# A change to a kernel

A Trainium2 kernel in Tile. Each change is traced through the code before it is run; then its result is given, and at the end why.

## The inputs

From the reference program:

~~~python
kernel_name = 'mk_gnn_preln_d2_gnn_r8_20d13c'
~~~

The reference program's inputs, by name, type and shape:

~~~text
x: float32 [1250, 512]
src: int32 [20000]
dst: int32 [20000]
L0_gnn_norm1_g: float32 [512]
L0_gnn_norm1_b: float32 [512]
L0_gnn_norm2_g: float32 [512]
L0_gnn_norm2_b: float32 [512]
L0_gnn_W_conv: float32 [512, 512]
L0_gnn_b_conv: float32 [512]
L0_gnn_Wq: float32 [512, 512]
L0_gnn_Wk: float32 [512, 512]
L0_gnn_Wv: float32 [512, 512]
L0_gnn_Wo: float32 [512, 512]
L0_gnn_proj: float32 [256, 64]
L1_gnn_eps: float32 []
L1_gnn_W1: float32 [512, 1024]
L1_gnn_b1: float32 [1024]
L1_gnn_g1: float32 [1024]
L1_gnn_be1: float32 [1024]
L1_gnn_W2: float32 [1024, 512]
L1_gnn_b2: float32 [512]
L1_gnn_g2: float32 [512]
L1_gnn_be2: float32 [512]
~~~

## The kernel

This version passes the check below. Parts that the changes do not touch are left out, as marked.

~~~python
import itertools
from contextlib import ExitStack
from types import SimpleNamespace
import concourse.bass as bass
import concourse.tile as tile
from concourse import bass_isa, mybir
from concourse.bass import ds
from concourse.masks import make_identity
from concourse._compat import with_exitstack
F32 = mybir.dt.float32
F16 = mybir.dt.float16
F32R = mybir.dt.float32r
# ... lines 13 to 16 left out
AX = mybir.AxisListType
PSUM = bass.MemoryType.PSUM
N, D, E = 1250, 512, 20000
HID = 2 * D
KD = D // 128
KH = HID // 128
TOK = 256
HEADS, DH, M = 8, 64, 256
NSPLIT = [(0, 417), (417, 417), (834, 416)]
ESPLIT = [(0, 418), (418, 416), (834, 416)]
# ... lines 27 to 29 left out
S = 128
NJ = -(-N // S)
ROWS = [min(S, N - j * S) for j in range(NJ)]
NT = TOK // 128
TG = 10
NGR = N // TG
# ... lines 36 to 46 left out
HN = 626
NH = HN // 2
P = 125
NB = N // P
NG, NC = 20, 8
W = 128
NW = -(-N // W)
NP = N + W
@with_exitstack
def sorted_graph(ctx: ExitStack, tc: tile.TileContext, ed, x, n1g, n1b, n2g, n2b, wconv, bconv,
                 wq, wk, wv, wo, proj, eps, w1, b1, g1, be1, w2, b2, g2, be2, out):
    nc = tc.nc
    const = ctx.enter_context(tc.tile_pool(name="const", bufs=1))
    nat = ctx.enter_context(tc.tile_pool(name="nat", bufs=1))
    tmp = ctx.enter_context(tc.tile_pool(name="tmp", bufs=2))
    ident, epsc = ed.ident, ed.epsc
    order = tc.keep_in_program_order
# ... lines 64 to 68 left out
    def layernorm_relu(s, groups, d, done):
        mv = tmp.tile([S, NJ, 2], F32, name="ln_mv")
        rs = tmp.tile([S, NJ], F32, name="ln_rs")
        nb = tmp.tile([S, NJ], F32, name="ln_nb")
        nc.gpsimd.memset(mv, 1.0)
        for js in groups:
            for j in js:
                st = tmp.tile([S, 6], F32, name="ln_st")
                nc.vector.bn_stats(st[:ROWS[j]], s[:ROWS[j], j, :])
                nc.vector.bn_aggr(mv[:ROWS[j], j, :], st[:ROWS[j]])
            g = slice(js[0], js[-1] + 1)
            nc.scalar.activation(rs[:, g], mv[:, g, 1], AF.Sqrt, bias=epsc, scale=1.0)
            nc.vector.reciprocal(rs[:, g], rs[:, g])
            nc.vector.scalar_tensor_tensor(nb[:, g], mv[:, g, 0], -1.0, rs[:, g], op0=ALU.mult, op1=ALU.mult)
            for j in js:
                n = ROWS[j]
                t = d(j)
                nc.scalar.activation(t[:n], s[:n, j, :], AF.Relu, bias=nb[:n, j:j + 1], scale=rs[:n, j:j + 1])
                done(j, t)
    def halves(hi, lo, t):
        nc.scalar.copy(hi, t)
        nc.vector.tensor_tensor(lo, t, hi.bitcast(F32), ALU.subtract)
    def keep_up(n, ps):
        for _ in range(n):
# ... lines 93 to 96 left out
    def affine(sb, st, g, b, shift=None):
        mv = tmp.tile([128, 2], F32, name="mv")
        r = tmp.tile([128, 2], F32, name="r")
        nc.vector.bn_aggr(mv, st.rearrange("p i s -> p (i s)"))
        nc.scalar.activation(r[:, 0:1], mv[:, 1:2], AF.Sqrt, bias=epsc, scale=1.0)
# ... lines 102 to 105 left out
        nc.vector.tensor_tensor(sb[:, 0:1], r[:, 0:1], vT[:, g:g + 1], ALU.mult)
        nc.vector.scalar_tensor_tensor(sb[:, 1:2], mv[:, 0:1], r[:, 1:2], vT[:, b:b + 1], op0=ALU.mult, op1=ALU.add)
    hT = nat.tile([128, KD, N], F32, name="hT", tag="T")
    wide = ctx.enter_context(ExitStack())
    adjp = wide.enter_context(tc.tile_pool(name="adj", bufs=1, side="right"))
    adj = adjp.tile([S, NJ, N], F32R, name="adj")
    hip = wide.enter_context(tc.tile_pool(name="hi", bufs=1, side="right"))
    x1 = hip.tile([S, NJ, D], F32, name="x1", tag="hi")
    att = wide.enter_context(ExitStack())
    ap1 = att.enter_context(tc.tile_pool(name="att", bufs=1))
    ap2 = att.enter_context(tc.tile_pool(name="att2", bufs=2))
    mm = att.enter_context(tc.tile_pool(name="mm", bufs=4, space=PSUM))
    sc = att.enter_context(tc.tile_pool(name="scores", bufs=1, space=PSUM))
    ohp = att.enter_context(tc.tile_pool(name="onehot", bufs=2))
# ... lines 120 to 131 left out
    wvt = weight(wv, "v", ap2, "w", bufs=1)
    vectors = dict(n1g=n1g, n1b=n1b, n2g=n2g, n2b=n2b, bconv=bconv, b1=b1, g1=g1, be1=be1, b2=b2, g2=g2, be2=be2)
    rows = sum(v.shape[0] // 128 for v in vectors.values())
    vec = edge.tile([rows, 128], F32, name="vec")
    vT = const.tile([128, rows], F32, name="vT")
    negT = const.tile([128, rows], F32, name="negT")
    col, at, r = {}, {}, 0
    for name, v in vectors.items():
        k = v.shape[0] // 128
        nc.sync.dma_start(vec[r:r + k, :], v.rearrange("(m p) -> m p", p=128))
# ... lines 142 to 152 stand in the diff
    def onehots(bt, parts=(BG,)):
        op = ohp.tile([128, BG, S, 2], F16, name="op")
        ok = ohp.tile([128, BG, NJ * TG, 2], F16, name="ok")
        q = 0
        for n in parts:
            qs = slice(q, q + n)
            for t, keys, iota in ((op, prow, ed.iop), (ok, kcol, ed.iok)):
                shape = [128, n, iota.shape[1], 2]
                i = nc.vector.tensor_tensor(t[:, qs], iota.unsqueeze(1).to_broadcast(shape),
                                            keys[:, bt, qs].unsqueeze(2).to_broadcast(shape), ALU.is_equal)
                if len(parts) > 1:
# ... lines 164 to 166 left out
    def count(bt, op, ok):
        acc = accp.tile([S, NJ, TB], F32, name="acc", tag="acc")
        for q in range(BG):
            for i in range(2):
                nc.tensor.matmul(acc[:, :, q * TG:(q + 1) * TG], op[:, q, :, i],
                                 ok[:, q, :, i].rearrange("p (j t) -> p j t", t=TG),
                                 start=(q == 0 and i == 0), stop=(q == BG - 1 and i == 1), skip_group_check=True)
        nc.scalar.copy(adj[:, :, bt * TB:(bt + 1) * TB], acc)
    def transposed(j, t):
        n = ROWS[j]
        ps = mm.tile([128, KD, S], F32, name="mm")
        for f in range(KD):
            nc.tensor.transpose(ps[:, f, :n], t[:n, f * 128:(f + 1) * 128], ident[:n, :n])
        nc.scalar.copy(hT[:, :, j * S:j * S + n], ps[:, :, :n])
    def nodes(js):
        layernorm_relu(x1, [js], lambda j: tmp.tile([S, D], F32, name="hn", tag="row"), transposed)
    def first_nodes():
        for j in range(NT):
            transposed(j, ed.x0[:, j, :])
# ... lines 186 to 200 stand in the diff
            else:
# ... lines 202 to 215 stand in the diff
        for a in range(2):
            order(nc.tensor.matmul(ps[:, a, :M], tT[a * 64:a * 64 + 64, b, t * 128:(t + 1) * 128],
                                   projT[a * 64:a * 64 + 64, :], start=True, stop=True))
        return ps[:, :, :M]
    projT = ap1.tile([128, M], F32, name="projT")
    kf = ap1.tile([128, NT, HEADS, M], F32, name="kf")
    kmx = ap1.tile([128, NT, HEADS], F32, name="kmx")
    pairs = [(t, b) for t in range(NT) for b in range(KD)]
    gc = ap1.tile([128, 2, KD], F32, name="gc")
    gst = ap1.tile([128, KD, len(ESPLIT), 6], F32, name="gst")
    steps = [(f, i) for f in range(KD) for i in range(len(ESPLIT))]
    xns = {}
    def normed(j, engine):
        n = ROWS[j]
        xn = ap2.tile([128, KD, S], F32, name="xn")
        for f in range(KD):
            src, gain, shift = hT[:, f, j * S:j * S + n], gc[:, 0, f:f + 1], gc[:, 1, f:f + 1]
            if engine is nc.scalar:
                nc.scalar.activation(xn[:, f, :n], src, AF.Identity, bias=shift, scale=gain)
# ... lines 235 to 237 left out
    def beside():
        first_nodes()
        ps = mm.tile([128, M], F32, name="mm")
        for c in range(2):
            nc.tensor.transpose(ps[:, c * 128:(c + 1) * 128], pr[:, c].rearrange("p i d -> p (i d)"), ident)
        nc.scalar.copy(projT, ps)
        yield
        keys = features(ed.wk, "k")
        try:
            for j in itertools.count(NT - 2, 2):
                next(keys)
                if NT <= j < NJ:
                    nodes([j, j + 1])
                yield
        except StopIteration as end:
            kT, kdg = end.value
        wqt = ed.wk
        nc.sync.dma_start(wqt, wq.rearrange("(k p) n -> p k n", p=128))
        ps = mm.tile([128, rows], F32, name="mm")
        nc.tensor.transpose(ps, vec, ident[:rows, :rows])
        nc.scalar.copy(vT, ps)
        nc.scalar.mul(negT, vT, -1.0)
        def stats(n):
            for f, i in itertools.islice(todo_stats, n):
# ... lines 262 to 267 stand in the diff
            nc.scalar.copy(kf[:, t, o:o + 2, :], ps)
            order(nc.vector.tensor_reduce(kmx[:, t, o:o + 2], ps, AX.X, ALU.max))
            if b == 0:
                pv = mm.tile([128, D], F32, name="mm")
# ... lines 272 to 297 stand in the diff
        nc.scalar.activation(gc[:, 0, :], gmv[:, :, 1], AF.Sqrt, bias=epsc, scale=1.0)
        nc.vector.reciprocal(gc[:, 0, :], gc[:, 0, :])
# ... lines 300 to 305 stand in the diff
        def exponentials(n):
            for t, o in itertools.islice(todo, n):
                nc.scalar.activation(kf[:, t, o, :], kf[:, t, o, :], AF.Exp, bias=kb[:, t, o:o + 1], scale=1.0)
                if o % quads == quads - 1:
                    hs = slice(o + 1 - quads, o + 1)
# ... lines 311 to 326 stand in the diff
        ps = accp.tile([S, D], F32, name="hw", tag="acc")
        for f in range(KD):
            order(nc.tensor.matmul(ps[:n], xn[:, f, :n], wct[:, f, :], start=(f == 0), stop=(f == KD - 1)))
        halves(hi[:n, j, :], lo[:n, j, :], ps[:n])
    qT = []
    rest = beside()
    nbt = N // TB
    ready = [onehots(0, (2, 3))]
    def batch(bt):
        if bt + 1 < nbt:
            ready.append(onehots(bt + 1, (BG,) if bt else (2, 3)))
        count(bt, *ready.pop(0))
    batches = iter(range(nbt))
# ... lines 340 to 355 stand in the diff
    DB = -(-NGR // DG)
    deg = ap1.tile([128, DB], F32, name="deg")
    dram = att.enter_context(tc.tile_pool(name="dram", bufs=1, space=bass.MemoryType.DRAM))
    row = dram.tile([1, N], F32, name="row")
    nc.gpsimd.memset(deg, 1.0)
    def degrees(b0, n):
        if b0 == 0:
            nc.vector.scalar_tensor_tensor(dist, ed.js, -float(JK), ed.kcol, op0=ALU.mult, op1=ALU.add)
        g0 = b0 * DG
        g1 = min(g0 + n * DG, NGR)
        shape = [128, g1 - g0, TG, 2]
        oh = tmp.tile(shape, F16, name="oh", tag="row")
        nc.vector.tensor_tensor(oh, ed.iok[:, :TG, :].unsqueeze(1).to_broadcast(shape),
                                dist[:, g0:g1].unsqueeze(2).to_broadcast(shape), ALU.is_equal)
        ps = mm.tile([128, n], F32, name="mm")
        for b in range(n):
            h0, h1 = b * DG, min((b + 1) * DG, g1 - g0)
            w = (h1 - h0) * TG
            for i in range(2):
                nc.tensor.matmul(ps[:w, b:b + 1], oh[:, h0:h1, :, i].rearrange("p g t -> p (g t)"), ed.ones[:, :1],
                                 start=(i == 0), stop=(i == 1), skip_group_check=True)
# ... lines 377 to 383 left out
        if b0 + n == DB:
            nc.vector.reciprocal(deg, deg)
            full, some = DG * TG, NGR // DG
            end = full * some
            nc.sync.dma_start(row[0, :end].rearrange("(k p) -> p k", p=full), deg[:full, :some])
            nc.sync.dma_start(row[0, end:].rearrange("(k p) -> p k", k=1), deg[:N - end, some:])
            nc.sync.dma_start(rdeg, row[:, :].to_broadcast([128, N]))
    kv = ap1.tile([128, 2, HEADS, DH + 1], F32, name="kv")
    ao = ap1.tile([128, NT, HEADS, DH], F32, name="ao")
    qfs, qfTs = {}, {}
    keps = ap1.tile([128, 1], F32, name="keps")
    nc.gpsimd.memset(keps, KEPS * M ** 0.5)
    def keyvalue(mb, q4):
        ps = mm.tile([128, 4, DH + 1], F32, name="mm")
# ... lines 398 to 404 left out
    def query(n):
        t, b = pairs[n]
        ps = scores(qT, t, b)
        o = 2 * b
        qb = ap2.tile([128, 2], F32, name="qb")
        nc.vector.tensor_reduce(qb, ps, AX.X, ALU.max)
        nc.vector.scalar_tensor_tensor(qb, qb, -1.0, qdg[:, t, o:o + 2], op0=ALU.mult, op1=ALU.subtract)
        qf = qfs[n] = ap2.tile([128, 2, M], F32, name="qf")
        for i in range(2):
            nc.scalar.activation(qf[:, i, :], ps[:, i, :], AF.Exp, bias=qb[:, i:i + 1], scale=1.0)
    def turn(n):
        pT = mm.tile([128, 2, 2, 128], F32, name="mm")
        for i in range(2):
            for mb in range(2):
                nc.tensor.transpose(pT[:, i, mb, :], qfs[n][:, i, mb * 128:(mb + 1) * 128], ident)
        qfTs[n] = ap2.tile([128, 2, 2, 128], F32, name="qfT")
        nc.scalar.activation(qfTs[n], pT, AF.Identity, bias=keps, scale=1.0)
    def attend(n):
        t, b = pairs[n]
        pa = mm.tile([128, 2, DH + 1], F32, name="mm")
# ... lines 425 to 429 left out
        z = ap2.tile([128, 2], F32, name="z")
        nc.vector.tensor_scalar(z, pa[:, :, DH], KEPS * M ** 0.5, None, op0=ALU.add)
        nc.vector.reciprocal(z, z)
        nc.vector.tensor_tensor(ao[:, t, 2 * b:2 * b + 2, :], pa[:, :, :DH], z.unsqueeze(2).to_broadcast([128, 2, DH]),
                                ALU.mult)
    wot = weight(wo, "o", ap2, "w", bufs=1)
    for i in range(len(pairs) + 2):
        if i < len(pairs):
            query(i)
        if i < 2:
            keyvalue(0, i)
            keyvalue(1, i)
        else:
            product(i)
        if 2 <= i < 5:
            degrees(4 * (i - 2), min(4, DB - 4 * (i - 2)))
# ... lines 446 to 452 stand in the diff
    assert not list(batches)
    aT = ap1.tile([128, KD, TOK], F32, name="aT", tag="tT")
    for f in range(KD):
        ps = mm.tile([128, TOK], F32, name="mm")
        for t in range(NT):
            nc.tensor.transpose(ps[:, t * 128:(t + 1) * 128],
                                ao[:, t, 2 * f:2 * f + 2, :].rearrange("p h d -> p (h d)"), ident)
        nc.scalar.copy(aT[:, f, :], ps)
    for b in range(KD):
        ps = mm.tile([128, TOK], F32, name="mm")
        for f in range(KD):
            nc.tensor.matmul(ps, wot[:, f, b * 128:(b + 1) * 128], aT[:, f, :], start=(f == 0), stop=(f == KD - 1))
        end = ap2.tile([128, 1], F32, name="end")
        bias = col["bconv"][:, b:b + 1]
        nc.scalar.activation(end, ps[:, TOK - 1:], AF.Identity, bias=bias, scale=1.0)
        nc.vector.scalar_tensor_tensor(hT[:, b, :TOK], hT[:, b, :TOK], bias, ps, op0=ALU.add, op1=ALU.add)
        nc.scalar.activation(hT[:, b, TOK:], hT[:, b, TOK:], AF.Identity, bias=end, scale=1.0)
    att.close()
    p2 = ctx.enter_context(tc.tile_pool(name="p2", bufs=1, reuse_waits="tile"))
    mm = ctx.enter_context(tc.tile_pool(name="mm2", bufs=8, space=PSUM, reuse_waits="tile"))
    banks = [mm.tile([128, 512], F32, name="mm") for _ in range(4 + len(ESPLIT))]
# ... lines 474 to 476 left out
    def add_rows(f):
        fs = slice(f * 128, (f + 1) * 128)
        for j0 in range(0, NJ, 4):
            js = range(j0, min(j0 + 4, NJ))
            ps = mm.tile([S, 4, 128], F32, name="mm")
            for j in js:
                nc.tensor.transpose(ps[:ROWS[j], j - j0, :], hT[:, f, j * S:j * S + ROWS[j]], ident)
            whole = [j for j in js if ROWS[j] == S]
            nc.vector.tensor_tensor(xs[:, j0:j0 + len(whole), fs], xs[:, j0:j0 + len(whole), fs],
                                    ps[:, :len(whole), :], ALU.add)
            for j in js:
                if j not in whole:
                    n = ROWS[j]
                    nc.vector.tensor_tensor(xs[:n, j, fs], xs[:n, j, fs], ps[:n, j - j0, :], ALU.add)
# ... lines 491 to 493 left out
    def early(js, part=0, cols=slice(0, HALF)):
        for j in js:
            nc.vector.bn_stats(st2[:ROWS[j], j, part, :], xs[:ROWS[j], j, cols])
    for f in range(KD):
        fs = slice(f * 128, (f + 1) * 128)
        st = tmp.tile([128, 3, 6], F32, name="st")
        for i, (n0, n) in enumerate(BSPLIT if f == KD - 1 else ESPLIT):
            c = slice(n0, n0 + n)
            ps = banks.pop(0)[:, :n] if banks else mm.tile([128, n], F32, name="mm")
            for part in (hi, lo):
                if part is lo and i == 1 and f > 0:
                    add_rows(f - 1)
                for j, k in enumerate(ROWS):
                    nc.tensor.matmul(ps, part[:k, j, fs], adj[:k, j, c],
# ... lines 508 to 517 left out
            if f == KD - 1 and i == 1:
                early(range(THIRDS), 1, slice(HALF, HALF + 128))
        sb = tmp.tile([128, 2], F32, name="sb")
        affine(sb, st, at["n2g"] + f, at["n2b"] + f)
        if f < KD - 1:
            nc.scalar.activation(hT[:, f, :], hT[:, f, :], AF.Identity, bias=sb[:, 1:2], scale=sb[:, 0:1])
    for n0, n in ((0, 128), (128, 384), (1024, 226)):
        nc.scalar.activation(hT[:, f, n0:n0 + n], hT[:, f, n0:n0 + n], AF.Identity, bias=sb[:, 1:2], scale=sb[:, 0:1])
    nc.vector.tensor_scalar(hT[:, f, 512:1024], hT[:, f, 512:1024], sb[:, 0:1], sb[:, 1:2], op0=ALU.mult, op1=ALU.add)
    e1 = tmp.tile([S, 1], F32, name="e1")
# ... lines 528 to 534 left out
    nc.gpsimd.tensor_tensor(left1[1, 0], left1[0, 0], left1[1, 0], ALU.subtract)
# ... lines 536 to 538 left out
    zT = nat.tile([128, KD, 2 * HN], F32, name="zT", tag="T")
    nc.gpsimd.memset(zT[:, :, N:], 0.0)
    mv = tmp.tile([S, NJ, 2], F32, name="ln_mv")
    rs = tmp.tile([S, NJ], F32, name="ln_rs")
    nb = tmp.tile([S, NJ], F32, name="ln_nb")
    nc.gpsimd.memset(mv, 1.0)
    idle = mm.tile([128, 512], F32, name="mm")
    keep_up(13, idle)
    groups = ((0,), (1,), (2,), (3,), (4, 5), (6, 7, 8, 9))
    turned = {}
    for g in groups:
        ps = mm.tile([S, 4, 128], F32, name="mm")
        for i, j in enumerate(g):
            n = ROWS[j]
            nc.tensor.transpose(ps[:n, i, :], hT[:, f, j * S:j * S + n], ident)
            turned[j] = ps[:n, i, :]
        if g[0] == 0 or g[-1] == NJ - 1:
            keep_up(4 if g[0] else 1, idle)
    def joined(j):
        n = ROWS[j]
        order(nc.vector.tensor_tensor(xs[:n, j, fs], xs[:n, j, fs], turned[j], ALU.add))
# ... lines 560 to 563 left out
    def root(g):
        w = slice(g[0], g[-1] + 1)
        nc.scalar.activation(rs[:, w], mv[:, w, 1], AF.Sqrt, bias=epsc, scale=1.0)
    def lows(j):
        n = ROWS[j]
        order(nc.vector.tensor_tensor(lo[:n, j, :], h2[:n, j, :], hi[:n, j, :].bitcast(F32), ALU.subtract))
    def quick(j, meanwhile):
        d = tmp.tile([S, D], F32, name="d", tag="row")
        order(nc.vector.tensor_scalar(d, xs[:, j, :], mv[:, j, 0:1], 0.0, op0=ALU.subtract, op1=ALU.max))
        order(nc.vector.reciprocal(rs[:, j:j + 1], rs[:, j:j + 1]))
        order(nc.vector.tensor_scalar(hi[:, j, :], d, rs[:, j:j + 1], None, op0=ALU.mult))
        nc.scalar.activation(h2[:, j, :], d, AF.Copy, scale=rs[:, j:j + 1])
        meanwhile()
    def first():
        joined(1)
# ... lines 579 to 581 left out
    def second():
        joined(2)
# ... lines 584 to 586 left out
    joined(0)
# ... lines 588 to 591 left out
    for g, after in zip(groups[2:], groups[3:] + ((),)):
        w = slice(g[0], g[-1] + 1)
        order(nc.vector.reciprocal(rs[:, w], rs[:, w]))
        order(nc.vector.scalar_tensor_tensor(nb[:, w], mv[:, w, 0], -1.0, rs[:, w], op0=ALU.mult, op1=ALU.mult))
        for j in g:
            n = ROWS[j]
            for t in (hi, h2):
                nc.scalar.activation(t[:n, j, :], xs[:n, j, :], AF.Relu, bias=nb[:n, j:j + 1], scale=rs[:n, j:j + 1])
        for j in after:
            joined(j)
# ... lines 602 to 606 left out
    def turn_rows(t, ps):
# ... lines 608 to 610 left out
        ps = mm.tile([128, KD, S], F32, name="mm")
        for f in range(KD):
            nc.tensor.transpose(ps[:, f, :n], z[:n, f * 128:(f + 1) * 128], ident[:n, :n])
        nc.scalar.copy(zT[:, :, t * S:t * S + n], ps[:, :, :n])
    def add_sources(t, j, ps, parts):
        n, k = ROWS[t], ROWS[j]
        for part in parts:
            nc.tensor.matmul(ps[:n], adj[:k, j, t * S:t * S + n], part[:k, j, :],
                             start=(part is hi and j == 0), stop=(part is lo and j == NJ - 1))
    gate = tmp.tile([128, 1], F32, name="gate")
    sums = {t: mm.tile([S, D], F32, name="mm") for t in range(6)}
# ... lines 622 to 626 left out
        sums[t] = mm.tile([S, D], F32, name="mm")
# ... lines 628 to 644 left out
    def sums_right(engine, r, t1, t2, t3):
        add(engine, t3, r[1, 1], r[1, 0], ALU.subtract)
        add(engine, t2, t3, r[0, 0], ALU.add)
        add(engine, t1, r[1, 0], r[0, 0], ALU.subtract)
    class Dense:
        def __init__(self, ops, m, half, out, b):
            self.ops, self.m, self.half, self.out, self.b = ops, m, half, out, b
            self.A, self.B = ([mm.tile([128, NH], F32, name="mm") for _ in range(2)] for _ in range(2))
            self.st = [tmp.tile([128, 4, 6], F32, name=f"st{i}", bufs=4) for i in range(2)]
            self.kept = {}
        def multiply(self, p, ks=None, halves=(0, 1)):
# ... lines 656 to 658 left out
            for i in halves:
                for k in range(n) if ks is None else ks:
                    order(nc.tensor.matmul(banks[i], left[:, k, m * 128:(m + 1) * 128],
                                           right[:, k, i * NH:(i + 1) * NH],
                                           start=(p in (1, 2, 5) and k == 0), stop=(k == n - 1), skip_group_check=True))
        def part(self, i, j, c):
            f, n0 = self.m + i * self.half, j * HN + c * NH
            n = min(NH, N - n0)
            return self.out[:, f, n0:n0 + NH], col[self.b][:, f:f + 1], self.st[i][:, 2 * j + c, :], \
                self.out[:, f, n0:n0 + n]
        def keep(self, p, i):
            t = self.kept[p] = p4.tile([128, 2, NH], F32, name="kept", bufs=4)
            for c in range(2):
                nc.scalar.activation(t[:, c, :], self.A[c], AF.Identity, bias=self.part(i, 0, c)[1], scale=1.0)
        def join(self, i, j, p):
# ... lines 674 to 676 left out
            self.stats(i, j)
        def stats(self, i, j):
            for c in range(2):
                _, _, st, whole = self.part(i, j, c)
                order(nc.vector.bn_stats(st, whole))
        def after(self, p):
# ... lines 683 to 693 left out
            elif p == 4:
                for c in range(2):
                    self.evict(c)
                self.stats(1, 0)
        def evict(self, c):
            o, b, _, _ = self.part(1, 0, c)
            nc.scalar.activation(o, self.A[c], AF.Identity, bias=b, scale=1.0)
        def measure(self, c):
            order(nc.vector.bn_stats(self.part(1, 0, c)[2], self.A[c]))
        def norm(self, i, g, be, shift=None):
            sb = tmp.tile([128, 2], F32, name="sb4", bufs=4)
            f = self.m + i * self.half
            affine(sb, self.st[i], at[g] + f, at[be] + f, shift)
            return f, sb
    w2t = weight(w2, "w2", p4, "w2")
    left2 = quarters(w2t)
    hid = p4.tile([128, KH, 2 * HN], F32, name="hid")
    s2, s4 = (p4.tile([128, KD // 2, HID // 2], F32, name=f"s{i}") for i in (2, 4))
    add(nc.gpsimd, s2, s1, left1[0, 0], ALU.subtract)
    add(nc.gpsimd, s4, left1[0, 1], s2, ALU.subtract)
    tz = p4.tile([128, 3, KD // 2, HN], F32, name="tz", tag="tz")
# ... lines 715 to 717 left out
    th = p2.tile([128, 2, KH // 2, HN], F32, name="th", tag="h2")
    def relu(d, i):
        f, sb = d.norm(i, "g1", "be1")
        nc.scalar.activation(hid[:, f, :], hid[:, f, :], AF.Relu, bias=sb[:, 1:2], scale=sb[:, 0:1])
    sw = None
    later = []
    for m0 in (0, 2):
        d = {c: Dense(ops1, m, KH // 2, hid, "b1") for c, m in zip("ab", (m0, m0 + 1))}
        for p, c in ((1, "a"), (2, "a"), (1, "b"), (2, "b"), (6, "a"), (6, "b"), (5, "a"), (5, "b"), (7, "a"), (7, "b"),
# ... lines 727 to 729 left out
            if late and p == 2:
# ... lines 731 to 733 left out
                add(nc.vector, tz[:, 2], r[0, 1], tz[:, 0], ALU.subtract)
            if p == 4:
                relu(d[c], 1)
            if m0 and (p, c) == (4, "b"):
                sw = p4.tile([128, 3, KH // 2, D // 2], F32, name="sw", tag="tz")
                add(nc.vector, sw[:, 0], left2[1, 0], left2[1, 1], ALU.add)
                add(nc.vector, sw[:, 1], sw[:, 0], left2[0, 0], ALU.subtract)
# ... lines 741 to 746 left out
                    while later:
                        sums_right(*later.pop(0))
    add(nc.vector, left2[1, 0], left2[0, 0], left2[1, 0], ALU.subtract)
    add(nc.vector, sw[:, 2], left2[0, 1], sw[:, 1], ALU.subtract)
    def apply(o, sb):
        for i, (n0, n) in enumerate(BSPLIT):
            c = o[:, n0:n0 + n]
            if i == 1:
                nc.scalar.activation(c, c, AF.Identity, bias=sb[:, 1:2], scale=sb[:, 0:1])
# ... lines 756 to 764 stand in the diff
            j0 = n0 // S
            js = range(j0, -(-(n0 + n) // S))
            ps = spare[next(place)]
# ... lines 768 to 773 stand in the diff
            order(nc.vector.scalar_tensor_tensor(xs[:, w, fs], ps[:, :len(whole), :], 0.0, xs[:, w, fs],
                                                 op0=ALU.max, op1=ALU.add))
            queue = nc.scalar if f == KD - 1 and i == 1 else nc.sync
            queue.dma_start(out[j0 * S:(j0 + len(whole)) * S, fs].rearrange("(j p) d -> p j d", p=S), xs[:, w, fs])
            for j in js:
                if j not in whole:
                    k = ROWS[j]
                    order(nc.vector.scalar_tensor_tensor(xs[:k, j, fs], ps[:k, j - j0, :], 0.0, xs[:k, j, fs],
                                                         op0=ALU.max, op1=ALU.add))
                    queue = nc.scalar if f == KD - 1 else nc.sync
                    queue.dma_start(out[j * S:j * S + k, fs], xs[:k, j, fs])
    o = nat.tile([128, KD, 2 * HN], F32, name="o", tag="T")
# ... lines 786 to 791 left out
                d.multiply(p, ks)
            if ks != ready:
                d.after(1)
                d.after(2)
    for k in range(KH // 2):
        add(nc.vector, rh[0, 1][:, k, :], rh[0, 1][:, k, :], th[:, 0, k, :], ALU.subtract)
    def take(d, p):
        d.multiply(p)
        d.after(p)
# ... lines 801 to 816 stand in the diff
    pieces(0, (0, 1, 2))
    order(nc.vector.tensor_scalar(b.st[1][:, 2:, 1::3], b.st[1][:, 2:, 1::3], col["b2"][:, 3:4], None, op0=ALU.subtract))
    take(b, 3)
    normed_rows(b, 0)
    b.multiply(4, halves=(0,))
    b.evict(0)
# ... lines 823 to 840 stand in the diff
    nc = tc.nc
    const = ctx.enter_context(tc.tile_pool(name="const", bufs=1))
    nat = ctx.enter_context(tc.tile_pool(name="nat", bufs=1))
    tmp = ctx.enter_context(tc.tile_pool(name="tmp", bufs=2))
    stat = ctx.enter_context(tc.tile_pool(name="stat", bufs=2, space=PSUM))
    ident = ed.ident
    ones = const.tile([128, 128], F32)
    nc.vector.memset(ones, 1.0)
    epsc = ed.epsc
    def row(v, name, pool=const):
# ... lines 851 to 861 left out
    def layernorm_relu(s, d):
        st = tmp.tile([P, NB, 6], F32, name="ln_st")
        mv = tmp.tile([P, NB, 2], F32, name="ln_mv")
        rs = tmp.tile([P, NB], F32, name="ln_rs")
        for j in range(NB):
            nc.vector.bn_stats(st[:, j, :], s[:, j, :])
            nc.vector.bn_aggr(mv[:, j, :], st[:, j, :])
            nc.scalar.activation(rs[:, j:j + 1], mv[:, j, 1:2], AF.Sqrt, bias=epsc[:P], scale=1.0)
            nc.vector.reciprocal(rs[:, j:j + 1], rs[:, j:j + 1])
            nc.vector.tensor_scalar(d[:, j, :], s[:, j, :], mv[:, j, 0:1], rs[:, j:j + 1],
                                    op0=ALU.subtract, op1=ALU.mult)
            nc.scalar.activation(d[:, j, :], d[:, j, :], AF.Relu)
    def batchnorm_stats(t, g, in_place):
# ... lines 875 to 877 left out
        nc.scalar.activation(mu, mu, AF.Copy, scale=1.0 / N)
        s = stat.tile([P, D], F32, name="stat")
        for j in range(NB):
            c = t[:, j, :] if in_place else tmp.tile([P, D], F32, name="c", tag="row")
            nc.vector.tensor_tensor(c, t[:, j, :], mu, ALU.subtract)
            sq = tmp.tile([P, D], F32, name="sq")
            nc.scalar.activation(sq, c, AF.Square)
            nc.tensor.matmul(s, ones[:P, :P], sq, start=(j == 0), stop=(j == NB - 1))
        sd = tmp.tile([P, D], F32, name="bn_sd", bufs=1)
        nc.scalar.activation(sd, s, AF.Sqrt, bias=epsc[:P], scale=1.0 / N)
# ... lines 888 to 896 left out
    g1r, b1r = row(n1g, "g1r"), row(n1b, "b1r")
    p1 = wide.enter_context(ExitStack())
    edge = p1.enter_context(tc.tile_pool(name="edge", bufs=1))
    ohp = p1.enter_context(tc.tile_pool(name="onehot", bufs=3))
    mm = p1.enter_context(tc.tile_pool(name="mm", bufs=3, space=PSUM))
    iot = edge.tile([P, N], F16, name="iot")
# ... lines 903 to 906 left out
    with tc.tile_pool(name="prep", bufs=1) as prep:
# ... lines 908 to 914 left out
        nc.gpsimd.iota(iot, pattern=[[1, N]], base=0, channel_multiplier=0,
# ... lines 916 to 921 left out
        for t, name in zip(raw, ("dst", "src")):
            f = prep.tile([NG, NC, P], F32, name=f"{name}_f")
            nc.vector.tensor_copy(f.rearrange("g k p -> g (k p)"), t)
            ps = mm.tile([P, NC, NG], F32, name="mm")
            for k in range(NC):
                nc.tensor.transpose(ps[:, k, :], f[:, k, :], ident[:NG, :NG])
# ... lines 928 to 932 left out
        nc.vector.tensor_reduce(rng[:, 0:1], flat[0], AX.XY, ALU.min)
        nc.vector.tensor_reduce(rng[:, 1:2], flat[0], AX.XY, ALU.max)
        diag = prep.tile([NG, 2, NG], F32, name="rdiag")
        for i in range(2):
            nc.vector.tensor_scalar(diag[:, i, :], ident[:NG, :NG], rng[:, i:i + 1], None, op0=ALU.mult)
        ps = mm.tile([P, 2, NG], F32, name="mm")
# ... lines 939 to 942 left out
        nc.vector.tensor_tensor(win, woff, lim[:, 0:1, :].to_broadcast([P, NW, NG]), ALU.add)
        nc.vector.tensor_scalar(win, win, float(N), None, op0=ALU.min)
        nc.vector.tensor_copy(base, win[0:1].rearrange("p w g -> p (w g)"))
        nc.vector.tensor_copy(ends[:, 0], cols[1])
        for w in range(NW):
            nc.vector.tensor_tensor(table[:, w, :, 1, :], cols[0],
                                    win[:, w, :].unsqueeze(2).to_broadcast([P, NG, NC]), ALU.subtract)
# ... lines 950 to 952 left out
        nc.vector.tensor_tensor(span, lim[0:1, 1, :], lim[0:1, 0, :], ALU.subtract)
        widest = prep.tile([1, 1], F32, name="widest")
        nc.vector.tensor_reduce(widest, span, AX.X, ALU.max)
# ... lines 956 to 959 left out
    def count_edges(accp, s, d, b):
        acc = accp.tile([P, 12 * W], F32, name="acc")
        for k in range(NC):
            oh = ohp.tile([P, N + W], F16, name="oh")
            nc.vector.tensor_scalar(oh[:, :N], iot, s[:, k:k + 1], None, op0=ALU.is_equal)
            nc.vector.tensor_scalar(oh[:, N:], iot[:, :W], d[:, k:k + 1], None, op0=ALU.is_equal)
            for j in range(NB):
                nc.tensor.matmul(acc[:, j * W:(j + 1) * W], oh[:, j * P:(j + 1) * P], oh[:, N:],
                                 start=(k == 0 and j % 4 == 0), stop=(k == NC - 1),
                                 skip_group_check=True)
# ... lines 970 to 972 left out
    with tc.tile_pool(name="acc", bufs=1, space=PSUM) as accp:
        for g in range(NG):
            b = nc.vector.value_load(base[0:1, g:g + 1], min_val=0, max_val=N)
            count_edges(accp, ends[:, 0, g, :], ends[:, 1, g, :], b)
    mu, gain = batchnorm_stats(h, g1r, in_place=False)
    att = p1.enter_context(ExitStack())
    ap1 = att.enter_context(tc.tile_pool(name="att", bufs=1))
    ap2 = att.enter_context(tc.tile_pool(name="att2", bufs=2))
    sc = att.enter_context(tc.tile_pool(name="scores", bufs=3, space=PSUM))
    NT = TOK // 128
    hT = ap1.tile([128, KD, TOK], F32, name="hT")
    for f in range(KD):
        ps = mm.tile([128, TOK], F32, name="mm")
        for j in range(-(-TOK // P)):
            n = min(P, TOK - j * P)
            nc.tensor.transpose(ps[:, j * P:j * P + n], h[:n, j, f * 128:(f + 1) * 128], ident[:n, :n])
        nc.scalar.copy(hT[:, f, :], ps)
    pr = ap1.tile([128, 2, 2, DH], F32, name="pr")
    for i in range(2):
        nc.sync.dma_start(pr[:, :, i, :], proj.rearrange("(c p) d -> p c d", p=128))
    projT = ap1.tile([128, M], F32, name="projT")
    ps = mm.tile([128, M], F32, name="mm")
    for c in range(2):
        nc.tensor.transpose(ps[:, c * 128:(c + 1) * 128], pr[:, c].rearrange("p i d -> p (i d)"), ident)
    nc.scalar.copy(projT, ps)
    half = ap1.tile([128, 2], F32, name="half")
    nc.vector.memset(half, 0.0)
    nc.vector.memset(half[0:64, 0:1], 0.5)
    nc.vector.memset(half[64:128, 1:2], 0.5)
    def at(head):
        return (head % 2) * KD + head // 2
    def features(w, name):
        wt = shared(w)
        tT = ap1.tile([128, KD, TOK], F32, name=f"{name}T", tag="tT")
        dg = ap1.tile([128, NT, HEADS], F32, name=f"{name}_dg")
        for b in range(KD):
            ps = mm.tile([128, TOK], F32, name="mm")
            for k in range(KD):
                nc.tensor.matmul(ps, wt[:, k, b * 128:(b + 1) * 128], hT[:, k, :],
                                 start=(k == 0), stop=(k == KD - 1))
            nc.scalar.activation(tT[:, b, :], ps, AF.Copy, scale=DH ** -0.25)
        ps = mm.tile([128, NT, KD, 2], F32, name="mm")
        for b in range(KD):
            sq = ap2.tile([128, TOK], F32, name="sq")
            nc.scalar.activation(sq, tT[:, b, :], AF.Square)
            for t in range(NT):
                nc.tensor.matmul(ps[:, t, b, :], sq[:, t * 128:(t + 1) * 128], half, start=True, stop=True)
        for t in range(NT):
            nc.vector.tensor_copy(dg[:, t, :].rearrange("p (a b) -> p a b", a=2),
                                  ps[:, t].rearrange("p b a -> p a b"))
        def scores(t, a, bb):
            ps = sc.tile([128, 2, M], F32, name="sc")
            for i in range(2):
                nc.tensor.matmul(ps[:, i, :], tT[a * 64:a * 64 + 64, 2 * bb + i, t * 128:(t + 1) * 128],
                                 projT[a * 64:a * 64 + 64, :], start=True, stop=True)
            return ps
        return dg, scores
    kdg, kscores = features(wk, "k")
    kf = ap1.tile([128, NT, HEADS, M], F32, name="kf")
    kmx = ap1.tile([128, NT, HEADS], F32, name="kmx")
    for t in range(NT):
        for a in range(2):
            for bb in range(2):
# ... lines 1036 to 1038 left out
                nc.vector.tensor_reduce(kmx[:, t, o:o + 2], kf[:, t, o:o + 2, :], AX.X, ALU.max)
    km1 = ap1.tile([128, HEADS], F32, name="km1")
    nc.vector.tensor_tensor(km1, kmx[:, 0, :], kmx[:, 1, :], ALU.max)
    kmall = ap1.tile([128, HEADS], F32, name="kmall")
    nc.gpsimd.partition_all_reduce(kmall, km1, 128, bass_isa.ReduceOp.max)
    kb = ap1.tile([128, NT, HEADS], F32, name="kb")
    for t in range(NT):
        nc.vector.scalar_tensor_tensor(kb[:, t, :], kmall, -1.0, kdg[:, t, :], op0=ALU.mult, op1=ALU.subtract)
        for o in range(HEADS):
            nc.scalar.activation(kf[:, t, o, :], kf[:, t, o, :], AF.Exp, bias=kb[:, t, o:o + 1], scale=1.0)
        nc.vector.tensor_scalar(kf[:, t], kf[:, t], M ** -0.5, KEPS, op0=ALU.mult, op1=ALU.add)
    wt = shared(wv)
    va = ap1.tile([128, NT, HEADS, DH + 1], F32, name="va")
    nc.gpsimd.memset(va, 1.0)
    for t in range(NT):
        ps = mm.tile([128, D], F32, name="mm")
# ... lines 1055 to 1058 left out
    kv = ap1.tile([128, 2, HEADS, DH + 1], F32, name="kv")
    for mb in range(2):
        for q4 in range(2):
            ps = mm.tile([128, 4, DH + 1], F32, name="mm")
# ... lines 1063 to 1068 left out
    qdg, qscores = features(wq, "q")
    ao = ap1.tile([128, NT, HEADS, DH], F32, name="ao")
    for t in range(NT):
        for a in range(2):
            for bb in range(2):
                ps = qscores(t, a, bb)
                o = a * KD + 2 * bb
                qb = ap2.tile([128, 2], F32, name="qb")
                nc.vector.tensor_reduce(qb, ps, AX.X, ALU.max)
                nc.vector.scalar_tensor_tensor(qb, qb, -1.0, qdg[:, t, o:o + 2], op0=ALU.mult, op1=ALU.subtract)
                qf = ap2.tile([128, 2, M], F32, name="qf")
                for i in range(2):
                    nc.scalar.activation(qf[:, i, :], ps[:, i, :], AF.Exp, bias=qb[:, i:i + 1], scale=1.0)
                nc.vector.tensor_scalar(qf, qf, M ** -0.5, KEPS, op0=ALU.mult, op1=ALU.add)
                pT = mm.tile([128, 2, 2, 128], F32, name="mm")
                for i in range(2):
                    for mb in range(2):
                        nc.tensor.transpose(pT[:, i, mb, :], qf[:, i, mb * 128:(mb + 1) * 128], ident)
                qT = ap2.tile([128, 2, 2, 128], F32, name="qfT")
                nc.scalar.copy(qT, pT)
                pa = mm.tile([128, 2, DH + 1], F32, name="mm")
# ... lines 1090 to 1094 left out
                z = ap2.tile([128, 2], F32, name="z")
# ... lines 1096 to 1101 left out
    LAST = TOK - 1
    aT = ap1.tile([128, KD, LAST + P], F32, name="aT")
    for f in range(KD):
        ps = mm.tile([128, TOK], F32, name="mm")
        for t in range(NT):
            nc.tensor.transpose(ps[:, t * 128:(t + 1) * 128],
                                ao[:, t, 2 * f:2 * f + 2, :].rearrange("p h d -> p (h d)"), ident)
        nc.scalar.copy(aT[:, f, :TOK], ps)
        nc.vector.tensor_copy(aT[:, f, TOK:], aT[:, f, LAST:TOK].to_broadcast([128, P - 1]))
    mixed = -(-TOK // P)
    for j in range(mixed + 1):
        c = j * P if j < mixed else LAST
        ps = mm.tile([P, D], F32, name="mm")
# ... lines 1115 to 1118 left out
    todo = nc.values_load(last[0:1, 0:1], min_val=NG, max_val=NG * NW)
    pairs = table.rearrange("p w g s k -> p (w g) s k")
    with tc.tile_pool(name="acc2", bufs=1, space=PSUM) as accp, tc.For_i(NG, todo, 1) as i:
        e = edge.tile([P, 1, 2, NC], F32, name="e")
        nc.vector.tensor_copy(e, pairs[:, ds(i, 1)])
        b = nc.vector.value_load(base[0:1, ds(i, 1)], min_val=0, max_val=N)
# ... lines 1125 to 1127 left out
    mm = ctx.enter_context(tc.tile_pool(name="mm2", bufs=6, space=PSUM))
# ... lines 1129 to 1132 left out
    bcr, g2r, b2r = row(bconv, "bcr", cp), row(n2g, "g2r", cp), row(n2b, "b2r", cp)
    xn = p2.tile([P, NB, D], F32, name="xn", tag="nat")
    for j in range(NB):
        nc.vector.tensor_tensor(xn[:, j, :], h[:, j, :], mu, ALU.subtract)
# ... lines 1137 to 1144 left out
    for n0, n in NSPLIT:
        ps = mm.tile([128, n], F32, name="mm")
# ... lines 1147 to 1152 left out
                ps = mm.tile([128, n], F32, name="mm")
# ... lines 1154 to 1160 left out
        ps = mm.tile([P, D], F32, name="mm")
# ... lines 1162 to 1190 left out
    ps = mm.tile([128, 3 * KH], F32, name="mm")
# ... lines 1192 to 1197 left out
        for i, (n0, n) in enumerate(NSPLIT):
            ps = mm.tile([128, n], F32, name="mm")
# ... lines 1200 to 1214 left out
        ps = mm.tile([P, D], F32, name="mm")
# ... lines 1216 to 1225 left out
def tile_gnn(ctx: ExitStack, tc: tile.TileContext, x, src, dst, *rest):
    nc = tc.nc
    pre = ctx.enter_context(tc.tile_pool(name="pre", bufs=1))
    ed = SimpleNamespace()
    order = tc.keep_in_program_order
    ed.ident = pre.tile([128, 128], F32, name="ident")
# ... lines 1232 to 1242 left out
    with tc.tile_pool(name="raw", bufs=1) as raw, tc.tile_pool(name="rawp", bufs=1, space=PSUM, side="right") as rawp:
# ... lines 1244 to 1280 left out
        make_identity(nc, ed.ident, nomemset=True)
# ... lines 1282 to 1322 left out
        order(nc.tensor.matmul(wps, wrong, one, start=True, stop=True))
# ... lines 1324 to 1326 left out
        for kind in range(2):
            order(nc.tensor.matmul(keys[kind], ed.ones[0:1, :], lead[:, kind], start=True, stop=False,
                                   skip_group_check=True))
# ... lines 1330 to 1369 left out
        order(nc.vector.scalar_tensor_tensor(ed.kcol, ed.js, float(JK), dist, op0=ALU.mult, op1=ALU.add))
# ... lines 1371 to 1400 left out
~~~

## The check

Each version is built for the chip and then run in the instruction-level simulator with its race detector on. The run must end, and the outputs must be finite and agree with the reference within bounds. A version can fail by a data race, a semaphore race, a deadlock, NaN or inf, wrong values, a read of memory that it has not written, or a refusal by the build. The simulator fills memory that was never written with NaN and refuses most reads of bytes that still belong to an earlier tile. Tile gives a tile its slot at its first write; tiles of one tag take their slots in the order in which the code first writes them, while other ready work may be reordered; a deadlock over slots is found when the kernel is built.

## Change 1, to the kernel above

~~~diff
--- before.py
+++ after.py
@@ -142,11 +142,11 @@
         col[name], at[name] = vT[:, r:r + k], r
         r += k
     wct = weight(wconv, "wconv", ap1, "wconv")
-    half = ap1.tile([128, KD, HEADS], F32, name="half")
+    QUAD = 128 // KD
+    half = ap1.tile([128, QUAD], F32, name="half")
     nc.gpsimd.memset(half, 0.0)
-    for b in range(KD):
-        for a in range(2):
-            nc.gpsimd.memset(half[a * 64:a * 64 + 64, b, 2 * b + a:2 * b + a + 1], 0.5)
+    for a in range(2):
+        nc.gpsimd.memset(half[a * 64:a * 64 + 64, a:a + 1], 0.5)
     va = ap1.tile([128, NT, HEADS, DH + 1], F32, name="va")
     nc.gpsimd.memset(va, 1.0)
     prow, kcol = (t.rearrange("p (b q) i -> p b q i", q=BG) for t in (ed.prow, ed.kcol))
@@ -186,15 +186,13 @@
     def features(wt, name):
         tT = ap1.tile([128, KD, TOK], F32, name=f"{name}T", tag="tT")
         dg = ap1.tile([128, NT, HEADS], F32, name=f"{name}_dg")
-        pd = mm.tile([HEADS, TOK], F32, name="mm")
+        squares = ap2.tile([128, KD, TOK], F32, name="sq", bufs=1)
         for b in range(KD):
             ps = mm.tile([128, TOK], F32, name="mm")
             for k in range(KD):
                 order(nc.tensor.matmul(ps, wt[:, k, b * 128:(b + 1) * 128], hT[:, k, :TOK],
                                        start=(k == 0), stop=(k == KD - 1)))
-            if b:
-                nc.tensor.matmul(pd, half[:, b - 1, :], sq, start=(b == 1), stop=False)
-            sq = ap2.tile([128, TOK], F32, name="sq")
+            sq = squares[:, b, :]
             if name == "k":
                 nc.scalar.activation(tT[:, b, :], ps, AF.Copy, scale=DH ** -0.25)
                 nc.scalar.activation(sq, tT[:, b, :], AF.Square)
@@ -202,14 +200,17 @@
                 nc.vector.tensor_scalar(tT[:, b, :], ps, DH ** -0.25, None, op0=ALU.mult)
                 nc.vector.tensor_tensor(sq, tT[:, b, :], tT[:, b, :], ALU.mult)
             yield
-        nc.tensor.matmul(pd, half[:, KD - 1, :], sq, start=False, stop=True)
-        d8 = ap2.tile([HEADS, TOK], F32, name="d8", tag="sq")
+        pd = mm.tile([128, TOK], F32, name="mm")
+        for b in range(KD):
+            order(nc.tensor.matmul(pd[b * QUAD:(b + 1) * QUAD], half, squares[:, b, :], start=True, stop=True,
+                                   skip_group_check=True))
+        d8 = tmp.tile([128, TOK], F32, name="d8", tag="row")
         nc.scalar.copy(d8, pd)
         yield
-        ps = mm.tile([128, NT, HEADS], F32, name="mm")
+        ps = mm.tile([128, NT, KD, QUAD], F32, name="mm")
         for t in range(NT):
-            nc.tensor.transpose(ps[:, t, :], d8[:, t * 128:(t + 1) * 128], ident[:HEADS, :HEADS])
-        nc.vector.tensor_copy(dg, ps)
+            nc.tensor.transpose(ps[:, t], d8[:, t * 128:(t + 1) * 128], ident)
+        nc.vector.tensor_copy(dg.rearrange("p t (b a) -> p t b a", a=2), ps[:, :, :, :2])
         return tT, dg
     def scores(tT, t, b):
         ps = sc.tile([128, 2, 512], F32, name="sc")
@@ -262,6 +263,7 @@
                 n0, w = ESPLIT[i]
                 nc.vector.bn_stats(gst[:, f, i, :], hT[:, f, n0:n0 + w])
         todo_stats = iter(steps)
+        queries = features(wqt, "q")
         for n, (t, b) in enumerate(pairs):
             ps = scores(kT, t, b)
             o = 2 * b
@@ -272,26 +274,11 @@
             order(nc.tensor.matmul(pv, hT[:, b, t * 128:(t + 1) * 128], wvt[:, b, :], start=(b == 0), stop=(b == KD - 1)))
             if b == KD - 1:
                 nc.scalar.copy(va[:, t, :, :DH], pv.rearrange("p (h d) -> p h d", d=DH))
-            if n in (4, 6):
+            if n % 2:
+                next(queries)
+            if n < 6:
                 stats(2)
             yield
-        km1 = ap1.tile([128, HEADS], F32, name="km1")
-        nc.vector.tensor_tensor(km1, kmx[:, 0, :], kmx[:, 1, :], ALU.max)
-        queries = features(wqt, "q")
-        next(queries)
-        stats(3)
-        ps = mm.tile([HEADS, 128], F32, name="mm")
-        nc.tensor.transpose(ps, km1, ident)
-        km8 = ap1.tile([HEADS, 1], F32, name="km8")
-        nc.vector.tensor_reduce(km8, ps, AX.X, ALU.max)
-        yield
-        next(queries)
-        kmall = mm.tile([128, HEADS], F32, name="mm")
-        nc.tensor.matmul(kmall, km8.to_broadcast([HEADS, 128]), ident[:HEADS, :HEADS], start=True, stop=True)
-        kb = ap1.tile([128, NT, HEADS], F32, name="kb")
-        for t in range(NT):
-            nc.vector.scalar_tensor_tensor(kb[:, t, :], kmall, -1.0, kdg[:, t, :], op0=ALU.mult, op1=ALU.subtract)
-        stats(len(steps))
         gmv = ap1.tile([128, KD, 2], F32, name="gmv")
         for f in range(KD):
             nc.vector.bn_aggr(gmv[:, f, :], gst[:, f].rearrange("p i s -> p (i s)"))
@@ -300,6 +287,18 @@
         nc.vector.tensor_tensor(gc[:, 0, :], gc[:, 0, :], col["n1g"], ALU.mult)
         nc.vector.tensor_tensor(gc[:, 1, :], gmv[:, :, 0], gc[:, 0, :], ALU.mult)
         nc.vector.tensor_tensor(gc[:, 1, :], col["n1b"], gc[:, 1, :], ALU.subtract)
+        km1 = ap1.tile([128, HEADS], F32, name="km1")
+        nc.vector.tensor_tensor(km1, kmx[:, 0, :], kmx[:, 1, :], ALU.max)
+        ps = mm.tile([HEADS, 128], F32, name="mm")
+        nc.tensor.transpose(ps, km1, ident)
+        km8 = ap1.tile([HEADS, 1], F32, name="km8")
+        nc.vector.tensor_reduce(km8, ps, AX.X, ALU.max)
+        next(queries)
+        kmall = mm.tile([128, HEADS], F32, name="mm")
+        nc.tensor.matmul(kmall, km8.to_broadcast([HEADS, 128]), ident[:HEADS, :HEADS], start=True, stop=True)
+        kb = ap1.tile([128, NT, HEADS], F32, name="kb")
+        for t in range(NT):
+            nc.vector.scalar_tensor_tensor(kb[:, t, :], kmall, -1.0, kdg[:, t, :], op0=ALU.mult, op1=ALU.subtract)
         yield
         quads = HEADS // 2
         todo = iter([(t, q * quads + o) for q in range(2) for t in range(NT) for o in range(quads)])
@@ -311,16 +310,15 @@
                     nc.vector.tensor_scalar(kf[:, t, hs], kf[:, t, hs], M ** -0.5, KEPS, op0=ALU.mult, op1=ALU.add)
         for n in range(2):
             xns[n] = normed(n, nc.vector)
+        for n in range(2):
+            exponentials(4)
+            product(n)
+            yield
+        exponentials(NT * HEADS)
         try:
-            for n in itertools.count():
-                next(queries)
-                exponentials(4)
-                if 1 <= n <= 2:
-                    product(n - 1)
-                yield
+            next(queries)
         except StopIteration as end:
             qT[:] = end.value
-        exponentials(NT * HEADS)
     def product(j):
         n = ROWS[j]
         xn = normed(j, nc.scalar) if j not in xns else xns[j]
@@ -340,16 +338,15 @@
     def some(n):
         for bt in itertools.islice(batches, n):
             batch(bt)
-    for n in (0, 0, 1, 1, 1, 0, 1, 1, 1, 1, 1, 1, 0, 1, 1, 0):
+    for n in (0, 1, 1, 0, 0, 0, 1, 0, 1, 0, 1, 0, 1, 1, 1):
         some(n)
         next(rest)
     build.close()
     lop = wide.enter_context(tc.tile_pool(name="lo", bufs=1, side="right", reuse_waits="tile"))
     hi = hip.tile([S, NJ, D], F32R, name="hi", tag="hi")
     lo = lop.tile([S, NJ, D], F32R, name="lo", tag="lo")
-    some(1)
     for _ in rest:
-        pass
+        some(1)
     rdeg = ed.wk.rearrange("p k n -> p (k n)")[:, :N]
     dist = ap1.tile([128, NGR, 2], I16, name="dist")
     DG = 128 // TG
@@ -446,7 +443,7 @@
         some(1)
         if 1 <= i <= len(pairs):
             turn(i - 1)
-        if i in (3, 5, 7):
+        if i in (0, 1, 3, 5, 7):
             some(1)
         if i >= 2:
             attend(i - 2)
@@ -756,9 +753,8 @@
             else:
                 order(nc.vector.tensor_scalar(c, c, sb[:, 0:1], sb[:, 1:2], op0=ALU.mult, op1=ALU.add))
     spare = []
-    place = itertools.cycle(range(4))
-    def pieces(f, parts):
-        fs = slice(f * 128, (f + 1) * 128)
+    place = iter([0, 1, 2, 3, 0, 1, 2, 3, 0, 1, 2, 4])
+    def turned(f, parts):
         todo = []
         for i in parts:
             n0, n = BSPLIT[i]
@@ -768,6 +764,11 @@
             for j in js:
                 order(nc.tensor.transpose(ps[:ROWS[j], j - j0, :], o[:, f, j * S:j * S + ROWS[j]], ident))
             todo.append((i, js, ps))
+        return todo
+    def pieces(f, parts):
+        joined(f, turned(f, parts))
+    def joined(f, todo):
+        fs = slice(f * 128, (f + 1) * 128)
         for i, js, ps in todo:
             j0, whole = js[0], [j for j in js if ROWS[j] == S]
             w = slice(j0, j0 + len(whole))
@@ -801,16 +802,16 @@
     def normed_rows(d, i):
         f, sb = d.norm(i, "g2", "be2")
         apply(o[:, f], sb)
-    def room():
-        spare.extend(mm.tile([S, 4, 128], F32, name="mm") for _ in range(2))
+    def room(n):
+        spare.extend(mm.tile([S, 4, 128], F32, name="mm") for _ in range(n))
     for d, p in ((a, 6), (a, 5), (a, 7), (b, 6), (a, 4)):
         take(d, p)
     normed_rows(a, 1)
-    room()
+    room(2)
     take(b, 5)
     pieces(2, (0, 1))
     take(a, 3)
-    room()
+    room(2)
     normed_rows(a, 0)
     pieces(2, (2,))
     take(b, 7)
@@ -823,18 +824,22 @@
     b.measure(0)
     last = KH // 2 - 1
     b.multiply(4, range(last), (1,))
-    pieces(1, (0, 1, 2))
+    room(1)
+    rows1 = turned(1, (0, 1, 2))
+    joined(1, rows1[:2])
     b.multiply(4, [last], (1,))
     b.measure(1)
     bias = col["b2"][:, 3:4]
     f, sb = b.norm(1, "g2", "be2", bias)
     end = tmp.tile([128, 1], F32, name="end")
-    nc.vector.scalar_tensor_tensor(end, bias, sb[:, 0:1], sb[:, 1:2], op0=ALU.mult, op1=ALU.add)
-    for n0, n in ((0, NH), (HN, N - HN)):
+    nc.scalar.activation(end, bias, AF.Identity, bias=sb[:, 1:2], scale=sb[:, 0:1])
+    for n0, n in ((HN, N - HN), (0, NH)):
         c = o[:, f, n0:n0 + n]
         order(nc.vector.tensor_scalar(c, c, sb[:, 0:1], sb[:, 1:2], op0=ALU.mult, op1=ALU.add))
     nc.scalar.activation(o[:, f, NH:HN], b.A[1], AF.Identity, bias=end, scale=sb[:, 0:1])
-    pieces(3, (0, 1, 2))
+    rows3 = turned(3, (2, 0, 1))
+    joined(1, rows1[2:])
+    joined(3, rows3)
 @with_exitstack
 def any_graph(ctx: ExitStack, tc: tile.TileContext, ed, x, src, dst, n1g, n1b, n2g, n2b, wconv, bconv,
              wq, wk, wv, wo, proj, eps, w1, b1, g1, be1, w2, b2, g2, be2, out):
~~~

### Trace

**Step 1. Hunks in order.**
- `half` becomes `[128, QUAD]` with QUAD = 32, one block for every b.
- `features`: `squares` `[128, KD, TOK]` in `ap2`, tag "sq", bufs=1. `pd` is a full 128-partition `mm` tile, four matmuls into 32-partition slices. `d8` moves to `tmp` tag "row". The transposes are 128×128 into `[128, NT, KD, QUAD]`.
- `queries` is created before the pairs loop and advanced on odd n. `stats(2)` runs for n < 6.
- The km1/km8/kmall/kb block moves after the gc block. The closing loop is rewritten.
- The batch counts change: the tuple, `for _ in rest`, and `i in (0, 1, 3, 5, 7)`.
- `pieces` splits into `turned` and `joined`. `place` is a 12-entry iterator; `room(n)` makes a fifth spare. `end` moves to ScalarE, and the last normalisation is reordered.

**Step 2. The half matrix and pd.** Does the head index survive? Column a of `half` is 0.5 on rows a*64..a*64+63 and the other 30 columns are zero. `pd[b * QUAD:(b + 1) * QUAD]` therefore has row 32b+a equal to half the square sum of head 2b+a. After the transpose, `ps[token, t, b, a]` holds it, and `ps[:, :, :, :2]` is `[128, 2, 4, 2]`, matching `dg.rearrange("p t (b a) -> p t b a", a=2)`. Head 2b+a, as before.

Are the four `start=True` matmuls safe in one bank? The Trainium skill's PSUM page says first_mm clears the bank × the quadrants written. The starts are 0, 32, 64 and 96, each one quadrant, so no group clears another. These are also legal column-tile starts with a 32-wide output. All 128 rows of `d8` come from written PSUM, zeros included, so the full transpose reads no NaN.

The transpose output `ps[:, t]` is `[128, 4, 32]` against a 128-wide identity: the same 128 contiguous elements, with one more dimension. Whether the builder compares dimension lists there is not printed; a residual doubt.

**Step 3. Generator counts.** `features` yields 4 + 1, then returns. `beside` yields 1 (projT), 5 for keys (j = 0, 2, 4, 6, 8; the sixth next ends it), 8 for pairs, 1 after kb: 15. The tuple has 15 entries, so `hi` and `lo` exist before next 16, which first runs `product(0)`. Two more yields, 16 and 17, then the end.

`queries`: nexts at n = 1, 3, 5, 7 produce b = 0..3. The next in the kmall block is the fifth (pd, d8). The one in the `try` is the sixth and raises StopIteration, so `qT[:]` is set.

**Step 4. Batches.** TG = 10 and BG = 5 (the parts (2, 3) must sum to BG), taking TB as 50, give 25. Old: 11 + 1 + 10 + 3 = 25. New: the tuple sums to 8, `rest` gives 2, the loop gives 10 plus 5: 25. The assertion holds.

**Step 5. stats.** len(ESPLIT) = 3 gives 12 steps; six calls of 2 end at n = 5, before `bn_aggr` of `gst`. All of hT is written by nodes [8, 9], at yield 6. `gc` precedes `normed`, and `kb` precedes `exponentials`. Of 16 exponentials, 4 + 4 and then the remaining 8 run.

**Step 6. Tag "tT".** `ap1` has bufs=1, and kT is read by `scores(kT, t, b)` up to n = 7, yet qT is now begun at n = 1. Deadlock? The first write of qT, `nc.vector.tensor_scalar(tT[:, b, :], ps, ...)`, waits for the release of kT, hence for scores at n = 7. The projections before that are ordered on TensorE but write only `mm` tiles.

First writes in `mm` (bufs=4):
- n = 0: pv0. n = 1: q0.
- n = 3: pv0 is copied to `va`, then q1.
- n = 4: pv1.
- n = 5: q2. Held: q0, q1, pv1, q2 = four.
- n = 6 and 7 need only `sc` and pv1, already held.

After scores 7, kT is free, pv1 is copied out, and q3 finds a slot. So four suffice exactly, and no scores matmul waits for a fifth.

The vector side: the qT write is not wrapped in `order`, while the kmx reductions are. The blocked write need not stand before them here: `stats(2)` comes between it and the next reduction in the code, and other ready work may pass. `squares` for q has one slot; its k readers were the earlier pd matmuls. The cycle qT → scores 7 → `sc` slot → reduction does not close back on qT.

**Step 7. d8 in "row".** 1 KiB fits the 2 KiB slot of `hn`. Its k copy needs an earlier `hn` freed by unordered transposes, whose `mm` tiles come before pd. For q, the next "row" user is `oh` in `degrees`, after d8's transposes. No cycle. Growth of "sq" is 4 KiB against 2 × 1 KiB; the total cannot be formed from printed lines.

**Step 8. hw and acc in accp.** After `build.close()`, hw0, a batch, hw1, a batch alternate in tag "acc". hw0 needs only xn and `wct`, and its release needs `halves`. The old code likewise used `accp` after the close for both; the batch between them now follows hw0 in the tag, but hw0 needs nothing from it.

**Step 9. The tail.** `place`: pieces(2, (0, 1)) takes 0, 1; pieces(2, (2,)) takes 2; pieces(0) takes 3, 0, 1; `turned(1)` takes 2, 3, 0; `turned(3, (2, 0, 1))` takes 1, 2, 4. Twelve values, exact. Spares 2 and 3 exist after the second `room(2)`, spare 4 after `room(1)`.

Does anything overwrite the deferred rows1[2] in spare 0? turned(3) uses 1, 2, 4 only. rows1[:2] in spares 2 and 3 are joined before spare 2 is reused.

Spare 4 needs a ninth slot of eight: the spares took a's four, so one of b's must go. b's accumulators are last read by take 3, `evict(0)`, the measures and the `b.A[1]` activation, all before the first write of spare 4, its only part being the last of turned(3). Closed.

**Step 10. Names and the end value.** `turned` was a dict and `joined(j)` a function in the same scope. Their printed calls (`joined(0)`, `first`, `second`, the group loop) run before the new defs; no printed call follows with the old meaning. `activation(end, bias, AF.Identity, bias=sb[:, 1:2], scale=sb[:, 0:1])` gives the same product and sum, with `[128, 1]` operands legal on ScalarE. The swapped ranges are disjoint, and `joined` takes j0 from its own js, so part 2 first writes the right rows.

**Step 11. Weighing.** No certain fault stands. The remaining doubts are the transpose output shape and the 2 KiB growth, both unprinted. The riskiest new access is the early qT write over kT's slot; it is closed by the unordered `tensor_scalar` and the count of four `mm` slots at n = 5. The forecast is a pass.

Verdict before the run: it passes the check (chance of passing: 77 in 100).

### Result

The version passed the check.

## Why change 1 passed

A near version deadlocked:

~~~text
DeadlockException: Deadlock detected!
Tile zT_1981 (needed by I-1982, InstMemset from kernel.py::536) is waiting for a slot of tag 'T' of pool 'nat' (bufs=1); all of that tag's slots are held by hT_260.
Tile o_872 (needed by I-873, InstDMACopy from kernel.py::67) is waiting for a slot of tag 'w' of pool 'att2' (bufs=1); all of that tag's slots are held by v_297.
Tile qT_585 (needed by I-594, InstTensorScalarPtr from kernel.py::202) is waiting for a slot of tag 'tT' of pool 'att' (bufs=1); all of that tag's slots are held by kT_372.
[cut]
~~~

From that version to this one (the hunks that bear on the fault; one other is left out):

~~~diff
--- before.py
+++ after.py
@@ -187,5 +187,5 @@
         tT = ap1.tile([128, KD, TOK], F32, name=f"{name}T", tag="tT")
         dg = ap1.tile([128, NT, HEADS], F32, name=f"{name}_dg")
-        pd = mm.tile([HEADS, TOK], F32, name="mm")
+        squares = ap2.tile([128, KD, TOK], F32, name="sq", bufs=1)
         for b in range(KD):
             ps = mm.tile([128, TOK], F32, name="mm")
@@ -193,7 +193,5 @@
                 order(nc.tensor.matmul(ps, wt[:, k, b * 128:(b + 1) * 128], hT[:, k, :TOK],
                                        start=(k == 0), stop=(k == KD - 1)))
-            if b:
-                nc.tensor.matmul(pd, half[:, b - 1, :], sq, start=(b == 1), stop=False)
-            sq = ap2.tile([128, TOK], F32, name="sq")
+            sq = squares[:, b, :]
             if name == "k":
                 nc.scalar.activation(tT[:, b, :], ps, AF.Copy, scale=DH ** -0.25)
@@ -203,12 +201,15 @@
                 nc.vector.tensor_tensor(sq, tT[:, b, :], tT[:, b, :], ALU.mult)
             yield
-        nc.tensor.matmul(pd, half[:, KD - 1, :], sq, start=False, stop=True)
-        d8 = ap2.tile([HEADS, TOK], F32, name="d8", tag="sq")
+        pd = mm.tile([128, TOK], F32, name="mm")
+        for b in range(KD):
+            order(nc.tensor.matmul(pd[b * QUAD:(b + 1) * QUAD], half, squares[:, b, :], start=True, stop=True,
+                                   skip_group_check=True))
+        d8 = tmp.tile([128, TOK], F32, name="d8", tag="row")
         nc.scalar.copy(d8, pd)
         yield
-        ps = mm.tile([128, NT, HEADS], F32, name="mm")
+        ps = mm.tile([128, NT, KD, QUAD], F32, name="mm")
         for t in range(NT):
-            nc.tensor.transpose(ps[:, t, :], d8[:, t * 128:(t + 1) * 128], ident[:HEADS, :HEADS])
-        nc.vector.tensor_copy(dg, ps)
+            nc.tensor.transpose(ps[:, t], d8[:, t * 128:(t + 1) * 128], ident)
+        nc.vector.tensor_copy(dg.rearrange("p t (b a) -> p t b a", a=2), ps[:, :, :, :2])
         return tT, dg
     def scores(tT, t, b):
~~~

The change could most easily have broken on `tT`, which has one slot: qT is begun at n = 1 while `scores(kT, t, b)` reads kT until n = 7. Two facts keep it building: the evictions of q0 to q2 can be postponed, and nothing that scores 7 waits for needs them.

The near version broke the second. There `nc.tensor.matmul(pd, half[:, b - 1, :], sq, start=(b == 1), stop=False)` stood inside the loop, so pd's first write needed `sq`, hence qT, hence kT's release. The setting's rule is that tiles of one tag are first written in code order. In `mm`, pd follows q1 (n = 3) and precedes pv1 (n = 4), so pv1 waited for pd. The `order` chain puts scores 5 behind pv1, and scores 6 and 7 follow it through the one `sc` slot, so kT was never released. The part of the message printed here names only the tT end, "all of that tag's slots are held by kT_372". The `T` and `w` lines are likely consequences.

This version collects `squares` and creates `pd = mm.tile([128, TOK], F32, name="mm")` after the loop. Held at n = 5 are q0, q1, pv1 and q2: four of four. The passing kernel began `queries` only after all pairs.

On a chip. No chip run of this version is shown, and a pass in the simulator leaves that open.

The trace in hindsight. The forecast was right. Step 6 decided it: it followed qT's wait for kT to scores 7 and counted exactly four `mm` slots at n = 5. It did not say that the late pd is what keeps qT out of pv1's way. Recounted: 15 yields, batches 8 + 2 + 10 + 5 = 25, statistics 6 × 2 = 12, twelve places. Step 4 took TB as 50, and steps 8 and 10 leaned on left-out lines. The pass settles the transpose output shape of step 2 and the space growth of step 7, for the build and simulator only.

To carry over. When a producer is started earlier while its single-slot predecessor is still read, list the first writes of every shared tag in code order up to that predecessor's last read; none of those needed for that read may depend on the blocked tile, and the tiles held must leave the needed ones their slots.
